# A change to a kernel

A Trainium2 kernel in raw Bass. Each change is traced through the code before it is run; then its result is given, and at the end why.

## The inputs

From the reference program:

~~~python
kernel_name = 'mk_seq_preln_d2_jaxref_r4_0e266a'
~~~

The reference program's inputs, by name, type and shape:

~~~text
L0_attn_x: float32 [1, 4096, 256]
L0_attn_Wk: float32 [64, 256]
L0_attn_Wv: float32 [64, 256]
L0_attn_Wq: float32 [64, 256]
L0_attn_fast_alpha: float32 []
L0_attn_slow_alpha: float32 []
L0_attn_nm_w1: float32 [128, 64]
L0_attn_nm_b1: float32 [128]
L0_attn_nm_w2: float32 [64, 128]
L0_attn_nm_b2: float32 [64]
L0_attn_ir_w1: float32 [64, 256]
L0_attn_ir_b1: float32 [64]
L0_attn_ir_w2: float32 [1, 64]
L0_attn_ir_b2: float32 [1]
L0_attn_pw: float32 [3, 256]
L0_attn_Wo: float32 [256, 64]
L0_attn_norm_w: float32 [64]
L0_ffn_w_router: float32 [256, 8]
L0_ffn_w1: float32 [8, 256, 1024]
L0_ffn_b1: float32 [8, 1024]
L0_ffn_w2: float32 [8, 1024, 256]
L0_ffn_b2: float32 [8, 256]
L1_attn_time_decay: float32 [256]
L1_attn_time_first: float32 [256]
L1_attn_W_tm: float32 [256, 768]
L1_attn_g1: float32 [256]
L1_attn_b1: float32 [256]
L1_attn_tmk: float32 [1, 1, 256]
L1_attn_tmv: float32 [1, 1, 256]
L1_attn_tmr: float32 [1, 1, 256]
L1_attn_W_cm: float32 [256, 1024]
L1_attn_W_cp: float32 [1024, 256]
L1_attn_g2: float32 [256]
L1_attn_b2: float32 [256]
L1_attn_cmk: float32 [1, 1, 256]
L1_attn_cmr: float32 [1, 1, 256]
L1_ffn_w1_w: float32 [1024, 256]
L1_ffn_w1_s: float32 [1024]
L1_ffn_w2_w: float32 [1024, 256]
L1_ffn_w2_s: float32 [1024]
L1_ffn_h1_w: float32 [1024, 1024]
L1_ffn_h1_s: float32 [1024]
L1_ffn_h2_w: float32 [1024, 1024]
L1_ffn_h2_s: float32 [1024]
L1_ffn_w3_w: float32 [256, 1024]
L1_ffn_w3_s: float32 [256]
~~~

## The kernel

This version passes the check below. Parts that the changes do not touch are left out, as marked.

~~~python
import concourse.bass as bass
from concourse import mybir
from contextlib import ExitStack
S, D, DS, HID, NE = 4096, 256, 64, 1024, 8
CH = 128
NC = S // CH
KT = D // 128
BT = 512
NB = S // BT
CPB = BT // CH
PJ = 3 * DS + 3
LOGIT = 0.8472978603872034
LEVELS = 7
TT = 256
# ... lines 15 to 23 left out
MT = MT_FULL + MIN_TILES * NE
# ... lines 25 to 44 left out
def build(nc, A):
    fp32, f32r, i32, u32 = mybir.dt.float32, mybir.dt.float32r, mybir.dt.int32, mybir.dt.uint32
    ALU, ACT, AX = mybir.AluOpType, mybir.ActivationFunctionType, mybir.AxisListType
    ds = bass.ds
    ctx = ExitStack()
    with ctx:
# ... lines 51 to 68 left out
        ym_d = nc.dram_tensor("moe_sorted", ((MT + 2) * TT, D), fp32, kind="Internal").ap()
# ... lines 70 to 75 left out
        slotz = sb("slotz", [128, NC, 2], i32)
        sloty = sb("sloty", [128, NC, 2], i32)
        gate1 = sb("gate1", [128, NC])
        gate2 = sb("gate2", [128, NC])
        tiles0 = sb("tiles0", [1, NE + 1], i32)
        own0 = sb("own0", [1, NE], i32)
        small = sb("small", [128, 16, NC])
# ... lines 83 to 89 left out
        CK = WORDS // (128 * NC)
        lowb = sb("lowb", [128, CK], i32)
        px = ctx.enter_context(ExitStack())
        x_tok = sb("x_tok", [128, NC, D], to=px)
        pz = ctx.enter_context(ExitStack())
        Z1 = sb("Z1", [128, NC, 256], to=pz)
        st1 = sb("st1", [128, KT, HID], to=pz)
        st2 = sb("st2", [128, HID // 128, D], to=pz)
        OH = sb("OH", [128, NC, 2, NE], to=pz)
        SF = sb("SF", [128, NC, 2], to=pz)
        LG = sb("LG", [128, NC, NE], to=pz)
# ... lines 101 to 103 left out
        PR = sb("PR", [128, NC, 200], to=pa)
# ... lines 105 to 114 left out
        st = sb("st", [128, NC, 6], to=pa)
        mv = sb("mv", [128, NC, 2], to=pa)
# ... lines 117 to 138 left out
        big = sb("big", [128, NC, DS], to=pa)
# ... lines 140 to 157 left out
        XP = (0, CPB, 2 * CPB, 4 * CPB, NC)
# ... lines 159 to 189 left out
        assert WORDS == NC * 128 * CK
        bulk = sem("weights_copied_and_zeros_stored")
        YF = 2 + MT_FULL
        fills = ((z1_d, 0, NE * S // 512), (ym_d, YF * TT // 512, (MT + 2) * TT // 512))
# ... lines 194 to 203 left out
        def _(sp):
# ... lines 205 to 215 left out
            sp.wait_ge(pp_ps, NC)
# ... lines 217 to 222 left out
        TURNS = NC // 2
# ... lines 224 to 231 left out
        def scatter(pool, b, lo, hi):
            pool.wait_ge(sl_rdy, b + 1)
            for i in range(lo, hi):
                c, n = b * CPB + i // 2, i % 2
                pool.indirect_dma_start(z1_d, bass.IndirectOffsetOnAxis(slotz[:, c, n:n + 1].bitcast(u32), 0),
                                        Z1[:, c, :], None).then_inc(scat, 16)
        @block.gpsimd
        def _(pool):
# ... lines 240 to 260 left out
            def turn(t):
                for j in range(2):
# ... lines 263 to 268 left out
                    if c + 2 < NC:
# ... lines 270 to 284 left out
        def _(dve):
# ... lines 286 to 321 left out
            groups = [slice(0, CPB), slice(CPB, 2 * CPB), slice(2 * CPB, 4 * CPB), slice(4 * CPB, NC)]
# ... lines 323 to 371 left out
            def token_weights():
                key_norms(slice(EARLY, NC), 6)
# ... lines 374 to 608 left out
            def exponents_of_gates():
                every = small[:, M1, :].rearrange("p (c o) -> p c o", o=1).broadcast_to([128, NC, NE])
# ... lines 611 to 671 left out
        def _(act):
# ... lines 673 to 783 left out
            def turn(u):
# ... lines 785 to 804 left out
                if u == 0:
                    key_roots(6, slice(EARLY, NC))
# ... lines 807 to 832 left out
            for i in range(NB):
                if i == 2:
                    roots(4, slice(4 * CPB, NC))
# ... lines 836 to 1189 left out
        def _(sp):
# ... lines 1191 to 1201 left out
            sp.wait_ge(scat, 16 * 2 * NC)
# ... lines 1203 to 1279 left out
        def _(act):
# ... lines 1281 to 1287 left out
            def store(n):
                act.wait_ge(y_rdy, n * 2 + 2)
                act.dma_start(ym_d[ds(n * TT, TT), :].rearrange("(j p) d -> p j d", p=128),
# ... lines 1291 to 1307 left out
        def _(dve):
# ... lines 1309 to 1321 left out
            go(V.tensor_tensor(oh, oh, cnt8[:, 1, :].rearrange("p (o e) -> p o e", o=1).broadcast_to([128, 2 * NC, NE]), ALU.mult))
# ... lines 1323 to 1325 left out
            go(V.tensor_copy(sloty[:, :, :].rearrange("p c n -> p (c n)"), sf))
# ... lines 1327 to 1347 left out
                            y(before, t)
                        dve.wait_ge(dn_ps, t * 2 + 2)
                    V.tensor_copy(hs[0][:, m:m + 2, :], h32[:, m:m + 2, :]).then_inc(h_st, 1)
                    dve.wait_ge(h_st, t * 4 + (i + 1))
                    V.tensor_tensor(hs[1][:, m:m + 2, :], h32[:, m:m + 2, :], f32(hs[0][:, m:m + 2, :]),
                                    ALU.subtract).then_inc(h_rdy, 1)
            rows_split(0)
            dve.wait_ge(wh_rdy, 2)
            V.tensor_tensor(w2s[0][1][:, :, :], st2[:, :, :], f32(w2s[0][0][:, :, :]), ALU.subtract).then_inc(w2_rdy, 1)
            dve.wait_ge(w2_rdy, 1)
            dve.wait_ge(ew_rdy, 1)
            dve.sem_inc(ew_free, 1)
            expert_tiles(dve, step)
            y(NE - 1, tile_count(dve))
        pblk.close()
        pb.close()
        pz.close()
        psem.close()
        KH = HID // 128
        pw_ = ctx.enter_context(ExitStack())
        wcm = [pw_.enter_context(nc.sbuf_tensor(f"wcm{h}", [128, KT, HID], f32r, side="right")) for h in "hl"]
        wcp = [pw_.enter_context(nc.sbuf_tensor(f"wcp{h}", [128, KH, D], f32r, side="right")) for h in "hl"]
        pc = ctx.enter_context(ExitStack())
        cst = sb("cst", [128, KT * HID], to=pc)
        NG = 4
        g1 = sb("g1", [128, NG, D], to=pc)
        g2 = sb("g2", [128, NG, D], to=pc)
        x2_rdy = sem("x2_ready")
        g_ld = [sem(f"gathered_{i}") for i in range(2 * NG)]
        early = cst[:, :].rearrange("p (n c d) -> p n c d", n=2, c=NG)
        def slot(c):
            return (early[:, 0, c - NG, :], early[:, 1, c - NG, :]) if NG <= c < 2 * NG else (g1[:, c % NG, :], g2[:, c % NG, :])
        def landed(c):
            return (g_ld[c], 32) if c < 2 * NG else (g_ld[c % NG], 32 * (c // NG))
        cw_ld, cw_hi, cw_rdy = (sem("channel_weights_loaded"), sem("channel_weights_high"), sem("channel_weights_split"))
        xa_d = nc.dram_tensor("after_time_mix", (D, S), fp32, kind="Internal").ap()
        sx_d = nc.dram_tensor("residual_sum", (D, S), fp32, kind="Internal").ap()
        x3_d = nc.dram_tensor("x3_T", (D, S), fp32, kind="Internal").ap()
        byk = lambda a: a.rearrange("(k p) n -> p k n", p=128)
        uw = sb("uw", [128, KT], to=pc)
        st3 = sb("st3", [128, NC, 6], to=pc)
        mv3 = sb("mv3", [128, NC, 2], to=pc)
        wtm = [sb(f"wtm{h}", [128, KT, 3 * D], f32r, to=pc) for h in "hl"]
        tk = sb("tk", [128, CPB, 2, D], to=pc)
        x2T = sb("x2T", [128, 2, KT, BT], to=pc)
        Z2 = sb("Z2", [128, 2, KT, BT + 1], to=pc)
        a3 = sb("a3", [128, KT, BT], to=pc)
        a3s = [sb(f"a3{h}", [128, KT, BT], f32r, to=pc) for h in "hl"]
        kvr = sb("kvr", [128, 2, 3, KT, BT], to=pc)
        stt_ = sb("wkv_state", [128, 4, KT, BT + 1], to=pc)
        tmp = sb("wkv_tmp", [128, 7, KT, BT], to=pc)
        dg = sb("diagonals", [128, 3 * KT, 128], to=pc)
        flat_ = lambda a: a.rearrange("p a k n -> p (a k n)")
        wst = flat_(tmp[:, 5:7, :, :])[:, 0:KT * 3 * D].rearrange("p (k n) -> p k n", k=KT)
        tmr_ = flat_(tmp[:, 0:1, :, :])[:, 0:3 * D]
        wt_ld, q_rdy, wts_rdy, dg_rdy = (sem("w_tm_loaded"), sem("vector_complements"),
                                               sem("w_tm_split"), sem("diagonals_ready"))
        st_rdy, tk_rdy, tk_free, xt_ps2, a3_f, a3_hi, a3_rdy = (
            sem("statistics_ready"), sem("tokens_ready"), sem("token_buffers_free"), sem("x_T_in_psum"), sem("a3_full"),
            sem("a3_high_part"), sem("a3_split"))
        zt_rdy, xT_cp, km_ps, km_out = sem("z_T_ready"), sem("x_T_ready"), sem("kvr_in_psum"), sem("kvr_taken")
        e_rdy, e_exp, sm_rdy, ln_d, mn_rdy, mn_exp, sg_d, xa_rdy, xa_out = (
            sem("exponents_ready"), sem("exponentials_done"), sem("sums_ready"), sem("logs_done"), sem("differences_ready"),
            sem("weights_done"), sem("share_done"), sem("xa_ready"), sem("xa_stored"))
        SQ = 8
        pblk = ctx.enter_context(ExitStack())
        block = pblk.enter_context(nc.Block(no_gpsimd_drain=True))
        MX, SM, LS, AV = range(4)
        @block.sync
        def _(sp):
            sp.dma_start(wst, byk(A["W_tm"])).then_inc(wt_ld, 16)
            sp.dma_start(tmr_, A["tm"].rearrange("(o n) -> o n", o=1).broadcast_to([128, 3 * D])).then_inc(wt_ld, 16)
            with sp.Fori(0, NB) as b:
                sp.wait_ge(xa_rdy, b + 1)
                sp.dma_start(byk(xa_d)[:, :, ds(b * BT, BT)], tmp[:, 5, :, :]).then_inc(xa_out, 16)
                sp.dma_start(byk(sx_d)[:, :, ds(b * BT, BT)], tmp[:, 6, :, :]).then_inc(xa_out, 16)
            sp.wait_ge(xa_out, 32 * NB)
        @block.gpsimd
        def _(pool):
            P = nc.gpsimd
            def gather(c):
                for n, g in enumerate(slot(c)):
                    pool.indirect_dma_start(g, None, ym_d,
                                            bass.IndirectOffsetOnAxis(sloty[:, c, n:n + 1].bitcast(u32), 0)).then_inc(landed(c)[0], 16)
            for c in range(2 * NG):
                gather(c)
            for c in range(2 * NG, NC):
                pool.wait_ge(x2_rdy, c - 2 * NG + 1 if c < 3 * NG else c - NG + 1)
                if c == 3 * NG:
                    pool.dma_start(cst[:, :].rearrange("p (k n) -> p k n", k=KT), byk(A["W_cm"])).then_inc(cw_ld, 16)
                gather(c)
            for n, w in enumerate((wcm, wcp)):
                pool.wait_ge(cw_ld, 16 * (n + 1))
                flat = [a[:, :, :].rearrange("p k n -> p (k n)") for a in w]
                P.tensor_copy(flat[0], cst[:, :]).then_inc(cw_hi, 1)
                pool.wait_ge(cw_hi, n + 1)
                P.tensor_tensor(flat[1], cst[:, :], f32(flat[0]), ALU.subtract).then_inc(cw_rdy, 1)
                pool.wait_ge(cw_rdy, n + 1)
                if n == 0:
                    pool.dma_start(cst[:, :].rearrange("p (k n) -> p k n", k=KH),
                                   A["W_cp"].rearrange("(k p) n -> p k n", p=128)).then_inc(cw_ld, 16)
        VE1, R1, VE2, R2, NM1, NM2 = 0, 1, 2, 3, 4, 5
        @block.vector
        def _(dve):
            V = nc.vector
            go = steps.on(dve)
            dve.wait_ge(v_ld, 16)
            for q_, s_ in ((QMK, TMK), (QMV, TMV), (QMR, TMR), (QCK, CMK), (QCR, CMR)):
                V.tensor_scalar(vec[:, q_, :], vec[:, s_, :], -1.0, 1.0, ALU.mult, ALU.add)
            V.tensor_tensor(uw[:, :], vec[:, W_, :], vec[:, U_, :], ALU.add)
            go(V.memset(epsv[:, 0:1], 1e-8))
            V.tensor_scalar(uw[:, :], uw[:, :], -1.0, None, ALU.mult)
            V.memset(epsv[:, 1:2], 1e-5).then_inc(q_rdy, 1)
            for n, v in ((MX, -1e38), (SM, 1.0), (LS, -1e38), (AV, 0.0)):
                V.memset(stt_[:, n, :, BT:BT + 1], v)
            def projection_weights():
                dve.wait_ge(wt_ld, 32)
                for k in range(KT):
                    last = V.tensor_tensor(wst[:, k, :], wst[:, k, :], tmr_, ALU.mult)
                go(last)
                go(V.tensor_copy(wtm[0][:, :, :], wst))
                V.tensor_tensor(wtm[1][:, :, :], wst, f32(wtm[0][:, :, :]), ALU.subtract).then_inc(wts_rdy, 1)
            plane = lambda n: tmp[:, n, :, :]
            E0, E1, SG, F1, F2, YA, YX = (plane(n) for n in range(7))
            prev, now = lambda n: stt_[:, n, :, 0:BT], lambda n: stt_[:, n, :, 1:BT + 1]
            def carry(n):
                go(V.tensor_copy(stt_[:, n, :, 0:1], stt_[:, n, :, BT:BT + 1]))
            def variances(b):
                cs = slice(b * CPB, (b + 1) * CPB)
                for c in range(b * CPB, (b + 1) * CPB):
                    dve.wait_ge(*landed(c))
                    last = V.scalar_tensor_tensor(x_tok[:, c, :], slot(c)[0], gate1[:, c:c + 1], x_tok[:, c, :],
                                                  ALU.mult, ALU.add)
                go(last)
                for c in range(b * CPB, (b + 1) * CPB):
                    V.scalar_tensor_tensor(x_tok[:, c, :], slot(c)[1], gate2[:, c:c + 1], x_tok[:, c, :],
                                           ALU.mult, ALU.add).then_inc(x2_rdy, 1)
                dve.wait_ge(x2_rdy, (b + 1) * CPB)
                for c in range(b * CPB, (b + 1) * CPB):
                    last = V.bn_stats(st3[:, c, :], x_tok[:, c, :])
                go(last)
                for c in range(b * CPB, (b + 1) * CPB):
                    last = V.bn_aggr(mv3[:, c, :], st3[:, c, :])
                go(last)
                go(V.tensor_scalar(small[:, VE1, cs], mv3[:, cs, 1], 1e-5, None, ALU.add))
                go(V.reciprocal(small[:, R1, cs], small[:, VE1, cs]))
                go(V.tensor_tensor(small[:, VE2, cs], small[:, R1, cs], mv3[:, cs, 1], ALU.mult))
                V.tensor_scalar(small[:, VE2, cs], small[:, VE2, cs], 1e-5, None, ALU.add).then_inc(sq_rdy, 1)
            def scales(b):
                cs = slice(b * CPB, (b + 1) * CPB)
                dve.wait_ge(sq_done, SQ + b + 1)
                go(V.reciprocal(small[:, R1, cs], small[:, VE1, cs]))
                go(V.reciprocal(small[:, R2, cs], small[:, VE2, cs]))
                go(V.tensor_tensor(small[:, R2, cs], small[:, R2, cs], small[:, R1, cs], ALU.mult))
                V.scalar_tensor_tensor(small[:, NM1, cs], mv3[:, cs, 0], -1.0, small[:, R1, cs], ALU.mult, ALU.mult)
                V.scalar_tensor_tensor(small[:, NM2, cs], mv3[:, cs, 0], -1.0, small[:, R2, cs], ALU.mult,
                                       ALU.mult).then_inc(st_rdy, 1)
            def low_part(b):
                dve.wait_ge(a3_hi, b + 1)
                V.tensor_tensor(a3s[1][:, :, :], a3[:, :, :], f32(a3s[0][:, :, :]), ALU.subtract).then_inc(a3_rdy, 1)
            def exponents(b):
                K_ = kvr[:, b % 2, 0, :, :]
                carry(MX)
                dve.wait_ge(km_out, b * 3 + 1)
                for k in range(KT):
                    last = V.tensor_tensor_scan(stt_[:, MX, k, 1:BT + 1], vec[:, W_, k:k + 1].broadcast_to([128, BT]),
                                                K_[:, k, :], stt_[:, MX, k, 0:1], ALU.add, ALU.max)
                go(last)
                V.tensor_tensor(E0, prev(MX), now(MX), ALU.subtract).then_inc(e_rdy, 1)
                V.tensor_tensor(E1, K_, now(MX), ALU.subtract).then_inc(e_rdy, 1)
            def sums(b):
                carry(SM)
                dve.wait_ge(e_exp, b + 1)
                for k in range(KT):
# ... lines 1522 to 2307 left out
~~~

## The check

Each version is built for the chip and then run in the instruction-level simulator with its race detector on. The run must end, and the outputs must be finite and agree with the reference within bounds. A version can fail by a data race, a semaphore race, a deadlock, NaN or inf, wrong values, a read of memory that it has not written, or a refusal by the build. The simulator fills memory that was never written with NaN and refuses most reads of bytes that still belong to an earlier tile.

## Change 1, to the kernel above

~~~diff
--- before.py
+++ after.py
@@ -1428,7 +1428,7 @@
             def gather(c):
                 for n, g in enumerate(slot(c)):
                     pool.indirect_dma_start(g, None, ym_d,
-                                            bass.IndirectOffsetOnAxis(sloty[:, c, n:n + 1].bitcast(u32), 0)).then_inc(landed(c)[0], 16)
+                                            bass.IndirectOffsetOnAxis(sloty[:, c, n:n + 1].bitcast(u32), 0), compute_op=ALU.add if n else ALU.bypass).then_inc(landed(c)[0], 16)
             for c in range(2 * NG):
                 gather(c)
             for c in range(2 * NG, NC):
~~~

### Trace

1. The diff has one hunk, in `gather(c)` on the gpsimd queue. It adds `compute_op=ALU.add if n else ALU.bypass`. For n = 0 the gather into `slot(c)[0]` stays a plain copy. For n = 1 the gather into `slot(c)[1]` becomes an accumulate. Buffers touched: `g2[:, c % NG, :]` and, for 4 <= c < 8, `early[:, 1, c - NG, :]` inside `cst`. Sources `ym_d` and `sloty`, the semaphores `g_ld`, and the shapes and increments of 16 are unchanged.

2. Operand legality. Is an accumulate allowed on this queue and memory? The Trainium skill, in its DMA page, ties per-element accumulate to the software path issued from GpSimd. This DMA is `pool.indirect_dma_start`, so the engine suits it. Destination and source are both fp32 (`ym_d` is fp32; `g1`, `g2` and `cst` carry no dtype argument, and `cst` is subtracted as fp32), so no cast is added. The exact signature of the builder call is not printed; nothing shown suggests a refusal.

3. What an accumulate reads. The same page states that an accumulating DMA reads its destination and writes it later. So each n = 1 gather now reads the 256 fp32 per partition of `slot(c)[1]` before storing. The question is who wrote those bytes, under that name, before.

4. First trips, c = 0..3. `slot(0)` is `(g1[:, 0, :], g2[:, 0, :])`, and c = 1, 2, 3 take g2 slots 1, 2, 3. `g2 = sb("g2", [128, NG, D], to=pc)` is allocated after `pblk.close()`, `pb.close()` and `pz.close()`. In the printed code of this phase, g2 is written by `gather` alone. No memset of g2 stands on vector, whose memsets here are `epsv` and `stt_`. The pool program begins with `for c in range(2 * NG): gather(c)` with no wait and no fill ahead. So the DMA for c = 0, n = 1 reads g2 slot 0 before any write to it under that name. Those bytes were either never written or hold data left by tensors of closed stacks, such as `Z1`, `st1` or `OH`.

5. Trips c = 4..7. `slot(4)` gives `early[:, 1, 0, :]`, a view of `cst`. `cst` is first loaded by `pool.dma_start(cst[:, :]...` at c == 3 * NG = 12, after these gathers. Hence these four also add onto unwritten bytes.

6. Middle trip, c = 8. The wait is `x2_rdy >= 8 - 8 + 1 = 1`. `slot(8)` is g1/g2 slot 0 again. That count of 1 means the vector op for c = 0 has read `slot(0)[1]`. For n = 0 the copy overwrites. For n = 1 the add now leaves chunk 0's rows plus chunk 8's rows in g2 slot 0, so `x_tok[:, 8, :]` would receive `gate2` times a sum of two tokens' expert rows. The final trip, c = 31, waits `x2_rdy >= 28`, the count for c = 27, and piles onto slot 3 in the same way. These values would be wrong even if g2 had started at zero.

7. Could the add be intended as y1 + y2 into one buffer? `slot(c)[0]` and `slot(c)[1]` are distinct regions, and `variances` still scales each by its own gate, so no base value is laid in the second region.

8. Races. Do the new destination reads overlap another access? Within a chunk, the n = 0 DMA writes `slot(c)[0]` and the n = 1 DMA touches `slot(c)[1]`, which are disjoint. Between c = 0 and c = 8 on g2 slot 0, vector waits `landed(0)` = (g_ld[0], 32), both gathers complete, then increments `x2_rdy`; pool waits for it. The two accumulates are ordered through that chain. Semaphore counts remain 16 per DMA, so `landed(8)` = (g_ld[0], 64) still holds, and no wait can starve.

9. Ranking. The first accumulate, c = 0 and n = 1, meets bytes never written as g2 on every schedule, before vector uses any result. The simulator refuses most reads of leftover earlier bytes, and never-written bytes are NaN. The stale sums from c = 8 onwards come later. The forecast is a failed check by an unwritten read at g2 slot 0; NaN or wrong values are the lesser possibilities, should the accumulate's read go unchecked.

Verdict before the run: it reads memory that it has not written, or goes out of bounds (chance of passing: 3 in 100).

### Result

The version read memory that it had not written, or went out of bounds.

~~~text
RuntimeError: Attempt to read data for sbuf tensor g2 (id: 93) accessed memory that's potentially conflicting with
  - Z1 (line 71, 
~~~

## Trying a fix

Step 4 found it, with steps 5 and 6 for cst and later chunks. Tensor g2 (id 93) is the accumulated destination; Z1 is its predecessor, likely allocated through line 71. The message is cut after that. Each add needs a zeroed slot; zeroing only g2 once would miss cst and reuse.

~~~diff
--- before.py
+++ after.py
@@ -1374,4 +1374,5 @@
         g2 = sb("g2", [128, NG, D], to=pc)
         x2_rdy = sem("x2_ready")
+        g_zero = sem("second_rows_zeroed")
         g_ld = [sem(f"gathered_{i}") for i in range(2 * NG)]
         early = cst[:, :].rearrange("p (n c d) -> p n c d", n=2, c=NG)
@@ -1427,4 +1428,6 @@
             P = nc.gpsimd
             def gather(c):
+                P.memset(slot(c)[1], 0.0).then_inc(g_zero, 1)
+                pool.wait_ge(g_zero, c + 1)
                 for n, g in enumerate(slot(c)):
                     pool.indirect_dma_start(g, None, ym_d,
~~~

Every chunk, 0 to 31, gets one memset and one increment, so the wait for c + 1 is exact and the add starts from zero. The existing x2_rdy waits protect reused slots before the memset, and W_cm loads only after chunks 4 to 7 are consumed. The remaining risks are one more semaphore in an unprinted total and the check's handling of an accumulating gather; neither weighs heavily. Chance of passing: 86 in 100.

The patched version passed the check.

The run confirms that zeroing `slot(c)[1]` for each chunk cures the fault, for `g2`, the `cst` slots and the reused slots, with the add kept; the patched version was not run on a chip. The new wait stands ahead of both gathers, so the n = 0 gather also waits for a memset that it does not need, and gives up that overlap. That `Z1` is allocated through line 71 is a guess at left-out code, which the try marks as likely; the printed call `Z1 = sb("Z1", [128, NC, 256], to=pz)` stands further down. The run passed with the added semaphore.

## Why change 1 failed

The deciding rule is that an accumulating DMA reads its destination and writes it later, which the Trainium skill's DMA page states; that most reads of an earlier tile's bytes are refused comes from the check.

Before the change both gathers only wrote their slots, and `variances` read a slot only after `landed(c)`. That protected `g2` and the `cst` slots without any fill.

A chip would be harmed as well: it would add `ym_d` rows to leftover bytes, and `variances` would multiply that by `gate2` into `x_tok`.

The trace in hindsight. The deciding steps that hold are 3 and 4, with 5 and 6 for the slots in `cst` and the reused ones.

Step 2 left the builder's signature open; the run settles it, since the kernel was built and reached the simulator. Step 4 left open whether the bytes were unwritten or a closed stack's; the message settles it for the failing access. Its claim on writers of `g2` covers printed lines only.

The stale sums of step 6 were not seen in a run, because the first version stopped earlier. The patched version zeroes each slot again after the wait on `x2_rdy`, so an earlier chunk's rows are gone before the add.

To carry over. When a DMA gather is changed from a plain copy to an accumulate, find who writes the destination, under that name, before the first trip, and whether a reused buffer still holds an earlier trip's rows.
